# Four-layer dense graph-attention kernel in raw Bass: pre-norm prologue and row-block attention loops on a serial semaphore chain

A Trainium2 kernel in raw Bass, reviewed for correctness before it was run.

## The reference

~~~python
import numpy as np
import jax
import jax.numpy as jnp
def _softmax(x, axis=-1):
    return jax.nn.softmax(x, axis=axis)
def _gelu(x):
    return jax.nn.gelu(x, approximate=True)
def _silu(x):
    return jax.nn.silu(x)
def _sigmoid(x):
    return jax.nn.sigmoid(x)
def _layernorm(x, axis=-1, eps=1e-5):
    m = jnp.mean(x, axis=axis, keepdims=True)
    v = jnp.var(x, axis=axis, keepdims=True)
    return (x - m) / jnp.sqrt(v + eps)
def _scatter_add(tgt, idx, src, axis=0):
    return tgt.at[idx].add(src)
def _segment_sum(src, seg, n):
    return jax.ops.segment_sum(src, seg, n)
kernel_name = 'mk_adj_preln_d4_adj_256_5be0ea'
def setup_inputs(seed: int = 0):
    np.random.seed(seed)
    _w = jnp.asarray
    def _rec_inputs():
        import jax
        import jax.numpy as jnp
        _gk = jax.random.key(seed)
        x = -0.000929 + 1 * jax.random.normal(jax.random.fold_in(_gk, 1), (4096, 256), jnp.float32)
        _a = jax.random.bernoulli(jax.random.fold_in(_gk, 2), 0.000976562, (4096, 4096))
        _a = jnp.logical_or(_a, jnp.swapaxes(_a, -1, -2))
        _a = jnp.logical_or(_a, jnp.eye(4096, dtype=bool))
        adj = _a.astype(jnp.int32)
        return x, adj
    x, adj = _rec_inputs()
    def _L0_gnn_setup():
        import jax, jax.numpy as jnp
        import numpy as np
        N, IN_DIM, OUT_DIM, HEADS = (4096, 256, 256, 4)
        HEAD_DIM = OUT_DIM // HEADS
        key = jax.random.key(seed)
        k1, k2, k3, k4 = jax.random.split(key, 4)
        h = jax.random.normal(k1, (N, IN_DIM), dtype=jnp.float32)
        adj = jax.random.randint(k2, (N, N), 0, 2).astype(jnp.int32)
        idx = jnp.arange(N)
        adj = adj.at[idx, idx].set(1)
        W = jax.random.normal(k3, (IN_DIM, OUT_DIM), dtype=jnp.float32) / np.sqrt(IN_DIM).astype(np.float32)
        a = jax.random.normal(k4, (HEADS, 2 * HEAD_DIM), dtype=jnp.float32) * 0.1
        return {'h': h, 'adj': adj, 'W': W, 'a': a}
    _L0_gnn_all = _L0_gnn_setup()
    _L0_gnn_in = {k: v for k, v in _L0_gnn_all.items() if k in ('W', 'a', )}
    del _L0_gnn_all
    def _L1_gnn_setup():
        import jax, jax.numpy as jnp
        import numpy as np
        NEG_INF = -9000000000000000.0
        key = jax.random.key(seed)
        k1, k2, k3, k4 = jax.random.split(key, 4)
        N, F = (8192, 256)
        node = jax.random.normal(k1, (N, F), dtype=jnp.float32)
        adj = jax.random.randint(k2, (N, N), 0, 2, dtype=jnp.int32)
        W = jax.random.normal(k3, (F, F), dtype=jnp.float32) * (1.0 / np.sqrt(F))
        a = jax.random.normal(k4, (2 * F, 1), dtype=jnp.float32) * (1.0 / np.sqrt(F))
        return {'node': node, 'adj': adj, 'W': W, 'a': a}
    _L1_gnn_all = _L1_gnn_setup()
    _L1_gnn_in = {k: v for k, v in _L1_gnn_all.items() if k in ('W', 'a', )}
    del _L1_gnn_all
    def _L2_gnn_setup():
        import jax, jax.numpy as jnp
        import numpy as np
        IN_FEATURES = 256
        OUT_FEATURES = 256
        HEADS = 4
        F_HEAD = OUT_FEATURES // HEADS
        N = 4096
        key = jax.random.key(seed)
        k_adj, k_in, k_w, k_phi = jax.random.split(key, 4)
        adj = jax.random.randint(k_adj, (N, N), 0, 2, dtype=jnp.int32)
        x = jax.random.normal(k_in, (N, IN_FEATURES), dtype=jnp.float32)
        lim_w = float(np.sqrt(6.0 / (IN_FEATURES + F_HEAD)))
        weights = jax.random.uniform(k_w, (HEADS, IN_FEATURES, F_HEAD), jnp.float32, -lim_w, lim_w)
        biases = jnp.zeros((HEADS, F_HEAD), jnp.float32)
        lim_p = float(np.sqrt(6.0 / (2 * F_HEAD + 1)))
        phis = jax.random.uniform(k_phi, (HEADS, 2 * F_HEAD, 1), jnp.float32, -lim_p, lim_p)
        return {'adj': adj, 'input': x, 'weights': weights, 'biases': biases, 'phis': phis}
    _L2_gnn_all = _L2_gnn_setup()
    _L2_gnn_in = {k: v for k, v in _L2_gnn_all.items() if k in ('weights', 'biases', 'phis', )}
    del _L2_gnn_all
    def _L3_gnn_setup():
        import jax, jax.numpy as jnp
        import numpy as np
        NHEAD = 4
        HEAD_DIM = 64
        def _split_heads(t):
            N = t.shape[0]
            return t.reshape(N, NHEAD, HEAD_DIM).transpose(1, 0, 2)
        key = jax.random.key(seed)
        ks = jax.random.split(key, 8)
        N, D = (8192, 256)
        s = 1.0 / np.sqrt(D)
        return {'x': jax.random.normal(ks[0], (N, D), dtype=jnp.float32), 'edge': jax.random.randint(ks[1], (N, N), 0, 2, dtype=jnp.int32), 'Wq': jax.random.normal(ks[2], (D, D), dtype=jnp.float32) * s, 'bq': jax.random.normal(ks[3], (D,), dtype=jnp.float32) * 0.01, 'Wk': jax.random.normal(ks[4], (D, D), dtype=jnp.float32) * s, 'bk': jax.random.normal(ks[5], (D,), dtype=jnp.float32) * 0.01, 'Wv': jax.random.normal(ks[6], (D, D), dtype=jnp.float32) * s, 'bv': jax.random.normal(ks[7], (D,), dtype=jnp.float32) * 0.01}
    _L3_gnn_all = _L3_gnn_setup()
    _L3_gnn_in = {k: v for k, v in _L3_gnn_all.items() if k in ('Wq', 'bq', 'Wk', 'bk', 'Wv', 'bv', )}
    del _L3_gnn_all
    return {
        "x": x,
        "adj": adj,
        "L0_gnn_W": _L0_gnn_in["W"],
        "L0_gnn_a": _L0_gnn_in["a"],
        "L1_gnn_W": _L1_gnn_in["W"],
        "L1_gnn_a": _L1_gnn_in["a"],
        "L2_gnn_weights": _L2_gnn_in["weights"],
        "L2_gnn_biases": _L2_gnn_in["biases"],
        "L2_gnn_phis": _L2_gnn_in["phis"],
        "L3_gnn_Wq": _L3_gnn_in["Wq"],
        "L3_gnn_bq": _L3_gnn_in["bq"],
        "L3_gnn_Wk": _L3_gnn_in["Wk"],
        "L3_gnn_bk": _L3_gnn_in["bk"],
        "L3_gnn_Wv": _L3_gnn_in["Wv"],
        "L3_gnn_bv": _L3_gnn_in["bv"],
    }
def reference(x, adj, L0_gnn_W, L0_gnn_a, L1_gnn_W, L1_gnn_a, L2_gnn_weights, L2_gnn_biases, L2_gnn_phis, L3_gnn_Wq, L3_gnn_bq, L3_gnn_Wk, L3_gnn_bk, L3_gnn_Wv, L3_gnn_bv):
    import jax
    import jax.numpy as jnp
    def _L0_gnn_ref(h, adj, W, a):
        import jax, jax.numpy as jnp
        import numpy as np
        N, IN_DIM, OUT_DIM, HEADS = (4096, 256, 256, 4)
        HEAD_DIM = OUT_DIM // HEADS
        n = h.shape[0]
        heads, two_d = a.shape
        d = two_d // 2
        Wh = (h @ W).reshape(n, heads, d)
        s_i = jnp.einsum('nhd,hd->nh', Wh, a[:, :d])
        s_j = jnp.einsum('nhd,hd->nh', Wh, a[:, d:])
        e = s_i[:, None, :] + s_j[None, :, :]
        e = jax.nn.leaky_relu(e, negative_slope=0.2)
        e = jnp.where((adj == 0)[:, :, None], -jnp.inf, e)
        alpha = jax.nn.softmax(e, axis=1)
        out = jnp.einsum('ijh,jhd->ihd', alpha, Wh).reshape(n, heads * d)
        return jax.nn.elu(out)
    def _L1_gnn_ref(node, adj, W, a):
        import jax, jax.numpy as jnp
        import numpy as np
        NEG_INF = -9000000000000000.0
        h = node @ W
        Fdim = W.shape[0]
        s1 = h @ a[:Fdim, 0]
        s2 = h @ a[Fdim:, 0]
        e = jax.nn.leaky_relu(s1[:, None] + s2[None, :], negative_slope=0.01)
        e = jnp.where(adj > 0, e, jnp.float32(NEG_INF))
        att = jax.nn.softmax(e, axis=1)
        return h + att @ node
    def _L2_gnn_ref(adj, input, weights, biases, phis):
        import jax, jax.numpy as jnp
        import numpy as np
        IN_FEATURES = 256
        OUT_FEATURES = 256
        HEADS = 4
        F_HEAD = OUT_FEATURES // HEADS
        N = 4096
        x_prime = jnp.einsum('nd,hdf->hnf', input, weights) + biases[:, None, :]
        phi_src = phis[:, :F_HEAD, 0]
        phi_dst = phis[:, F_HEAD:, 0]
        s_src = jnp.einsum('hnf,hf->hn', x_prime, phi_src)
        s_dst = jnp.einsum('hnf,hf->hn', x_prime, phi_dst)
        S = s_src[:, :, None] + s_dst[:, None, :]
        S = jax.nn.leaky_relu(S, negative_slope=0.2)
        mask = adj.astype(jnp.float32) + jnp.eye(N, dtype=jnp.float32) > 0
        S_masked = jnp.where(mask[None, :, :], S, jnp.float32(-1000000000.0))
        attention = jax.nn.softmax(S_masked, axis=-1)
        h = jnp.einsum('hij,hjf->hif', attention, x_prime)
        h_concat = jnp.transpose(h, (1, 0, 2)).reshape(N, HEADS * F_HEAD)
        return h_concat
    def _L3_gnn_ref(x, edge, Wq, bq, Wk, bk, Wv, bv):
        import jax, jax.numpy as jnp
        import numpy as np
        NHEAD = 4
        HEAD_DIM = 64
        def _split_heads(t):
            N = t.shape[0]
            return t.reshape(N, NHEAD, HEAD_DIM).transpose(1, 0, 2)
        q = _split_heads(x @ Wq + bq)
        k = _split_heads(x @ Wk + bk)
        v = _split_heads(x @ Wv + bv)
        mask = (edge.T.astype(jnp.float32) - 1.0) * 10000.0
        scores = jnp.einsum('hnd,hmd->hnm', q, k) / np.sqrt(HEAD_DIM)
        scores = scores + mask[None, :, :]
        attn = jax.nn.softmax(scores, axis=-1)
        ctx = jnp.einsum('hnm,hmd->hnd', attn, v)
        return ctx.transpose(1, 0, 2).reshape(x.shape[0], NHEAD * HEAD_DIM)
    h = jnp.maximum(_layernorm(x, axis=-1), 0.0)
    x = x + _L0_gnn_ref(h, adj, L0_gnn_W, L0_gnn_a)
    h = jnp.maximum(_layernorm(x, axis=-1), 0.0)
    x = x + _L1_gnn_ref(h, adj, L1_gnn_W, L1_gnn_a)
    h = jnp.maximum(_layernorm(x, axis=-1), 0.0)
    x = x + _L2_gnn_ref(adj, h, L2_gnn_weights, L2_gnn_biases, L2_gnn_phis)
    h = jnp.maximum(_layernorm(x, axis=-1), 0.0)
    x = x + _L3_gnn_ref(h, adj, L3_gnn_Wq, L3_gnn_bq, L3_gnn_Wk, L3_gnn_bk, L3_gnn_Wv, L3_gnn_bv)
    return x
_drawn_inputs = setup_inputs
def setup_inputs(seed=0):
    import zlib
    import numpy as np
    out = dict(_drawn_inputs(seed))
    spreads = {'L2_gnn_biases': (0.0, 0.1)}
    factors = {'L3_gnn_bq': 64.0, 'L3_gnn_bk': 64.0, 'L3_gnn_bv': 8.0}
    for name, (base, spread) in spreads.items():
        noise = np.random.default_rng([zlib.crc32(name.encode()), seed]).standard_normal(out[name].shape)
        drawn = base * np.exp(spread * noise) if base else spread * noise
        out[name] = jnp.asarray(drawn.astype(out[name].dtype))
    for name, factor in factors.items():
        out[name] = (out[name] * factor).astype(out[name].dtype)
    return out
~~~

## The kernel

A first version; none has passed the check yet.

The kernel computes the four residual graph-attention layers entirely in float32. Each layer loads its weights, then runs a 32-trip prologue that normalises rows, projects them and stages values, scores and transposed q/k in DRAM. A second 32-trip loop then forms one 128-row block of masked softmax attention over all 4096 columns. Every step waits for the step before it, and every engine waits for all final semaphore values at the end of each trip and phase, so single buffers can be reused without further synchronisation.

~~~python
import concourse.bass as bass
from concourse import mybir
from contextlib import ExitStack
F32 = mybir.dt.float32
BF16 = mybir.dt.bfloat16
FP8 = mybir.dt.float8e4
I32 = mybir.dt.int32
ALU = mybir.AluOpType
ACT = mybir.ActivationFunctionType
AX = mybir.AxisListType.X
P = 128
N = 4096
D = 256
T = N // P
SLOTS = 24
KT = 10
EC = KT * P
FW = 1288
EPS = 1e-5
SEG = -1e38
ENGINES = ("sync", "gpsimd", "scalar", "vector", "tensor")
class Layer:
    def __init__(self, n, heads, slope, big):
        self.n, self.heads, self.slope, self.big = n, heads, slope, big
        self.hd = D // heads
LAYERS = [Layer(0, 4, 0.2, 1e30), Layer(1, 1, 0.01, 9e15), Layer(2, 4, 0.2, 1e9), Layer(3, 4, None, None)]
class Sem:
    def __init__(self, handle):
        self.h, self.n = handle, 0
class Queues:
    def __init__(self):
        self.q = {e: [] for e in ENGINES}
    def put(self, eng, fn, *waits, sem=None, by=1):
        self.q[eng].append((fn, waits, sem, by))
        if sem is not None:
            sem.n += by
            return sem, sem.n
    def emit(self, eng, e, i=None, per=None):
        seen = {}
        for fn, waits, sem, by in self.q[eng]:
            for w in waits:
                if w is None:
                    continue
                s, v = w
                if per is None:
                    if seen.get(s, 0) >= v:
                        continue
                    seen[s] = v
                    e.wait_ge(s.h, v)
                else:
                    e.wait_ge(s.h, i * per[s] + v)
            ins = fn(e) if per is None else fn(e, i)
            if sem is not None:
                ins.then_inc(sem.h, by)
def wide(ap, axis, n):
    a = ap.unsqueeze(axis)
    shape = list(a.shape)
    shape[axis] = n
    return a.to_broadcast(shape)
def last_of(*instructions):
    return instructions[-1]
class Dense:
    def __init__(self, nc, ctx, io, sems):
        self.nc, self.io, self.sems = nc, io, sems
        self.phases = []
        sb = lambda n, s, d=F32: ctx.enter_context(nc.sbuf_tensor("d_" + n, s, d))
        dr = lambda n, s: nc.dram_tensor("d_" + n, s, F32).ap()
        self.c16 = sb("c", [P, N])
        self.a16 = sb("a", [P, N])
        self.mk = sb("mk", [P, N])
        self.adj = sb("adj", [P, N], I32)
        self.srow = sb("srow", [P, N])
        self.cols = sb("cols", [P, N])
        self.v = sb("v", [P, T, D])
        self.kt = sb("kt", [P, 2, N])
        self.ident = sb("ident", [P, P])
        self.one = sb("one", [1, P])
        self.rowid = sb("rowid", [P, 1])
        self.wx = sb("wx", [P, 2, 3 * D])
        self.bx = sb("bx", [1, 3 * D])
        self.ab = sb("ab", [P, 2, D])
        self.x = sb("x", [P, D])
        self.h = sb("h", [P, D])
        self.hT = sb("hT", [P, 2, P])
        self.pr = sb("pr", [P, 3 * D])
        self.qT = sb("qT", [P, 2, P])
        self.y = sb("y", [P, D])
        self.st = sb("st", [P, 16])
        self.s = sb("s", [P, 4])
        self.xd = [io["x"]] + [dr(f"x{n}", [N, D]) for n in range(1, 4)] + [io["out"]]
        self.vd, self.hd = dr("vd", [N, D]), dr("hd", [N, D])
        self.sid, self.sjd = dr("sid", [N, 4]), dr("sjd", [4, N])
        self.qd, self.kd = dr("qd", [P, 2, N]), dr("kd", [P, 2, N])
        self.rd = dr("rd", [P, T])
    def begin(self):
        self.Q, self.at, self.before = Queues(), None, {s: s.n for s in self.sems.values()}
    def step(self, eng, fn, dma=False):
        self.at = self.Q.put(eng, fn, self.at, sem=self.sems["dma" if dma else eng], by=16 if dma else 1)
    def end(self, n):
        per = {s: s.n - self.before[s] for s in self.before}
        final = {s: s.n for s in self.before if per[s]}
        for s in self.before:
            s.n = self.before[s] + n * per[s]
        self.phases.append((self.Q, n, per, final))
    def emit(self, eng, e):
        for Q, n, per, final in self.phases:
            if n == 1:
                Q.emit(eng, e)
                for s, v in final.items():
                    e.wait_ge(s.h, v)
            else:
                with e.Fori(0, n) as i:
                    Q.emit(eng, e, i, per)
                    for s, v in final.items():
                        e.wait_ge(s.h, i * per[s] + v)
    def load(self, out, src):
        self.step("scalar", lambda e, i=None: e.dma_start(out, src(i) if callable(src) else src,
                                                       allow_slow_non_contiguous=True), dma=True)
    def store(self, dst, src):
        self.step("scalar", lambda e, i=None: e.dma_start(dst(i) if callable(dst) else dst, src,
                                                       allow_slow_non_contiguous=True), dma=True)
    def rows(self, dram):
        return lambda i: dram[bass.ds(i * P, P), :]
    def weights(self, L):
        io, wx, ab, bx = self.io, self.wx, self.ab, self.bx
        H, hd = L.heads, L.hd
        load_weights(L, io, wx, ab, bx, self.load)
        if L.n == 3:
            return
        for s in (1, 0):
            dst = D + (H if s == 0 else 0)
            self.step("vector", lambda e, i=None, s=s: e.tensor_tensor(
                self.c16[:, 0:2 * D].rearrange("p (k n) -> p k n", k=2), wx[:, :, 0:D],
                wide(ab[:, s, :], 1, 2), ALU.mult))
            self.step("vector", lambda e, i=None, dst=dst: e.tensor_reduce(
                wx[:, :, dst:dst + H], self.c16[:, 0:2 * D].rearrange("p (k h d) -> p k h d", k=2, h=H), AX, ALU.add))
            if L.n == 2:
                self.step("vector", lambda e, i=None, s=s: e.tensor_tensor(
                    self.c16[0:1, 0:D], bx[0:1, 0:D], ab[0:1, s, :], ALU.mult))
                self.step("vector", lambda e, i=None, dst=dst: e.tensor_reduce(
                    bx[0:1, dst:dst + H], self.c16[0:1, 0:D].rearrange("p (h d) -> p h d", h=H), AX, ALU.add))
    def prologue(self, L, ps):
        st, x, h, pr = self.st, self.x, self.h, self.pr
        H = L.heads
        self.begin()
        self.load(x[:], self.rows(self.xd[L.n]))
        self.step("vector", lambda e, i: e.bn_stats(st[:, 0:6], x[:]))
        self.step("vector", lambda e, i: last_of(e.memset(st[:, 15:16], 0.0), e.bn_aggr(st[:, 6:8], st[:, 0:6])))
        self.step("vector", lambda e, i: e.tensor_scalar(st[:, 8:9], st[:, 7:8], EPS, None, ALU.add))
        self.step("scalar", lambda e, i: e.activation(st[:, 9:10], st[:, 8:9], ACT.Sqrt))
        self.step("vector", lambda e, i: e.reciprocal(st[:, 10:11], st[:, 9:10]))
        self.step("vector", lambda e, i: e.tensor_scalar(h[:], x[:], st[:, 6:7], st[:, 10:11], ALU.subtract, ALU.mult))
        self.step("vector", lambda e, i: e.tensor_scalar(h[:], h[:], 0.0, None, ALU.max))
        self.step("tensor", lambda e, i: last_of(*[
            e.transpose(ps[0][:, P * k:P * k + P], h[:, P * k:P * k + P], self.ident[:]) for k in range(2)]))
        self.step("vector", lambda e, i: e.tensor_copy(self.hT[:].rearrange("p k m -> p (k m)"), ps[0][:, 0:D]))
        cols = 3 * D if L.n == 3 else D + 2 * H
        parts = [(0, min(cols, 512), 1)] + ([(512, cols, 2)] if cols > 512 else [])
        for a, b, k in parts:
            def project(e, i, a=a, b=b, k=k):
                for c in range(2):
                    m = e.matmul(ps[k][:, 0:b - a], self.hT[:, c, :], self.wx[:, c, a:b], start=(c == 0),
                                 stop=(c == 1 and L.n < 2))
                if L.n >= 2:
                    m = e.matmul(ps[k][:, 0:b - a], self.one[0:1, :], self.bx[0:1, a:b], start=False, stop=True)
                return m
            self.step("tensor", project)
            self.step("vector", lambda e, i, a=a, b=b, k=k: e.tensor_copy(pr[:, a:b], ps[k][:, 0:b - a]))
        if L.n == 3:
            self.store(self.rows(self.vd), pr[:, 2 * D:3 * D])
            for j, dst in ((0, self.qd), (1, self.kd)):
                self.step("tensor", lambda e, i, j=j: last_of(*[
                    e.transpose(ps[0][:, P * k:P * k + P], pr[:, D * j + P * k:D * j + P * k + P], self.ident[:])
                    for k in range(2)]))
                self.step("vector", lambda e, i: e.tensor_copy(self.qT[:].rearrange("p k m -> p (k m)"), ps[0][:, 0:D]))
                self.store(lambda i, dst=dst: dst[:, :, bass.ds(i * P, P)], self.qT[:])
        else:
            self.store(self.rows(self.vd), h[:] if L.n == 1 else pr[:, 0:D])
            if L.n == 1:
                self.store(self.rows(self.hd), pr[:, 0:D])
            self.store(lambda i: self.sjd[0:H, bass.ds(i * P, P)].rearrange("h p -> p h"), pr[:, D:D + H])
            self.store(lambda i: self.sid[bass.ds(i * P, P), 0:H], pr[:, D + H:D + 2 * H])
        self.end(T)
    def attend(self, L, ps):
        H, hd = L.heads, L.hd
        c16, a16, mk, st, y, x = self.c16, self.a16, self.mk, self.st, self.y, self.x
        self.begin()
        self.load(self.v[:], self.vd.rearrange("(t p) d -> p t d", p=P))
        if L.n == 3:
            self.load(self.kt[:], self.kd)
        self.end(1)
        self.begin()
        V = lambda fn: self.step("vector", fn)
        if L.n == 3:
            self.load(self.adj[:].rearrange("p (t n) -> p t n", t=T),
                      lambda i: self.io["adj"].rearrange("(t p) n -> p t n", p=P)[:, :, bass.ds(i * P, P)])
            V(lambda e, i: e.tensor_copy(c16[:], self.adj[:]))
            for g in range(8):
                self.step("tensor", lambda e, i, g=g: last_of(*[
                    e.transpose(ps[0][:, P * k:P * k + P], c16[:, 512 * g + P * k:512 * g + P * k + P], self.ident[:])
                    for k in range(4)]))
                V(lambda e, i, g=g: e.tensor_scalar(mk[:, 512 * g:512 * g + 512], ps[0][:], -1.0, 10000.0, ALU.add, ALU.mult))
            self.load(self.qT[:], lambda i: self.qd[:, :, bass.ds(i * P, P)])
        else:
            self.load(self.adj[:], self.rows(self.io["adj"]))
            V(lambda e, i: e.tensor_copy(mk[:], self.adj[:]))
            if L.n == 2:
                self.load(self.rowid[:], lambda i: self.rd[:, bass.ds(i, 1)])
                V(lambda e, i: e.scalar_tensor_tensor(mk[:], self.cols[:], self.rowid[:], mk[:], ALU.is_equal, ALU.max))
            V(lambda e, i: e.tensor_scalar(mk[:], mk[:], -1.0, L.big, ALU.add, ALU.mult))
            self.load(self.s[:, 0:H], lambda i: self.sid[bass.ds(i * P, P), 0:H])
        for h in range(H):
            if L.n == 3:
                r = 64 * (h % 2)
                for g in range(8):
                    self.step("tensor", lambda e, i, g=g, r=r, h=h: e.matmul(
                        ps[1][:], self.qT[r:r + 64, h // 2, :], self.kt[r:r + 64, h // 2, 512 * g:512 * g + 512],
                        start=True, stop=True))
                    V(lambda e, i, g=g: e.scalar_tensor_tensor(
                        c16[:, 512 * g:512 * g + 512], ps[1][:], 0.125, mk[:, 512 * g:512 * g + 512], ALU.mult, ALU.add))
            else:
                self.load(self.srow[:], lambda i, h=h: self.sjd[h:h + 1, :].partition_broadcast(P).rearrange("q o n -> q (o n)"))
                V(lambda e, i, h=h: e.tensor_scalar(c16[:], self.srow[:], self.s[:, h:h + 1], None, ALU.add))
                V(lambda e, i: e.scalar_tensor_tensor(c16[:], c16[:], L.slope, c16[:], ALU.mult, ALU.max))
                V(lambda e, i: e.tensor_tensor(c16[:], c16[:], mk[:], ALU.add))
            V(lambda e, i: e.reduce_max(st[:, 0:1], c16[:], AX))
            V(lambda e, i: e.tensor_scalar(st[:, 1:2], st[:, 0:1], -1.0, None, ALU.mult))
            self.step("scalar", lambda e, i: e.activation(c16[:], c16[:], ACT.Exp, bias=st[:, 1:2], accum_out=st[:, 2:3]))
            for g in range(8):
                self.step("tensor", lambda e, i, g=g: last_of(*[
                    e.transpose(ps[2][:, P * k:P * k + P], c16[:, 512 * g + P * k:512 * g + P * k + P], self.ident[:])
                    for k in range(4)]))
                V(lambda e, i, g=g: e.tensor_copy(a16[:, 512 * g:512 * g + 512], ps[2][:]))
            self.step("tensor", lambda e, i, h=h: last_of(*[
                e.matmul(ps[3][:, 0:hd], a16[:, P * k:P * k + P], self.v[:, k, hd * h:hd * h + hd],
                         start=(k == 0), stop=(k == T - 1)) for k in range(T)]))
            V(lambda e, i: e.reciprocal(st[:, 3:4], st[:, 2:3]))
            V(lambda e, i, h=h: e.tensor_scalar(y[:, hd * h:hd * h + hd], ps[3][:, 0:hd], st[:, 3:4], None, ALU.mult))
        self.load(x[:], self.rows(self.xd[L.n]))
        if L.n == 0:
            V(lambda e, i: e.tensor_scalar(self.h[:], y[:], 0.0, None, ALU.min))
            self.step("scalar", lambda e, i: e.activation(self.h[:], self.h[:], ACT.Exp))
            V(lambda e, i: e.scalar_tensor_tensor(x[:], y[:], 0.0, x[:], ALU.max, ALU.add))
            V(lambda e, i: e.scalar_tensor_tensor(x[:], self.h[:], -1.0, x[:], ALU.add, ALU.add))
        else:
            V(lambda e, i: e.tensor_tensor(x[:], x[:], y[:], ALU.add))
            if L.n == 1:
                self.load(self.h[:], self.rows(self.hd))
                V(lambda e, i: e.tensor_tensor(x[:], x[:], self.h[:], ALU.add))
        self.store(self.rows(self.xd[L.n + 1]), x[:])
        self.end(T)
    def build(self, ps):
        self.begin()
        self.step("gpsimd", lambda e, i=None: e.memset(self.ident[:], 0.0))
        self.step("gpsimd", lambda e, i=None: e.affine_select(
            out=self.ident[:], in_=self.ident[:], compare_op=ALU.not_equal, fill=1.0, base=0,
            pattern=[[-1, P]], channel_multiplier=1))
        self.step("gpsimd", lambda e, i=None: e.memset(self.one[:], 1.0))
        self.step("gpsimd", lambda e, i=None: e.iota(self.c16[:, 0:T], [[P, T]], base=0, channel_multiplier=1,
                                                     allow_small_or_imprecise_dtypes=True))
        self.store(self.rd, self.c16[:, 0:T])
        self.step("gpsimd", lambda e, i=None: e.iota(self.cols[:], [[1, N]], base=0, channel_multiplier=0,
                                                     allow_small_or_imprecise_dtypes=True))
        self.end(1)
        for L in LAYERS:
            self.begin()
            self.weights(L)
            self.end(1)
            self.prologue(L, ps)
            self.attend(L, ps)
def load_weights(L, io, wx, ab, bx, load):
    if L.n == 3:
        for j, w in enumerate("qkv"):
            load(wx[:, :, D * j:D * j + D], io["W" + w].rearrange("(k p) n -> p k n", p=P))
            load(bx[0:1, D * j:D * j + D], io["b" + w].unsqueeze(0))
        return
    if L.n == 2:
        for k in range(2):
            load(wx[:, k, 0:D].rearrange("p (h f) -> p h f", h=4),
                 io["weights"][:, P * k:P * k + P, :].rearrange("h p f -> p h f"))
        load(bx[0:1, 0:D], io["biases"].rearrange("h f -> (h f)").unsqueeze(0))
    else:
        load(wx[:, :, 0:D], io[f"W{L.n}"].rearrange("(k p) n -> p k n", p=P))
    for s in range(2):
        if L.n == 0:
            v = io["a0"][:, 64 * s:64 * s + 64]
        elif L.n == 1:
            v = io["a1"][D * s:D * s + D, :].rearrange("n o -> o n")
        else:
            v = io["phis"][:, 64 * s:64 * s + 64, :].rearrange("h d o -> h (d o)")
        load(ab[:, s, :].rearrange("p (h d) -> p h d", h=L.heads), v.partition_broadcast(P))
def program(nc, x, adj, W0, a0, W1, a1, weights, biases, phis, Wq, bq, Wk, bk, Wv, bv, out):
    io = dict(x=x, adj=adj, W0=W0, a0=a0, W1=W1, a1=a1, weights=weights, biases=biases, phis=phis,
              Wq=Wq, bq=bq, Wk=Wk, bk=bk, Wv=Wv, bv=bv, out=out)
    with ExitStack() as ctx:
        ps = [ctx.enter_context(nc.psum_tensor(f"ps{n}", [P, 512], F32)) for n in range(8)]
        sems = {n: Sem(ctx.enter_context(nc.semaphore("g_" + n))) for n in ENGINES + ("dma",)}
        with ExitStack() as own:
            general = Dense(nc, own, io, sems)
            general.build(ps)
        block = ctx.enter_context(nc.Block())
        @block.gpsimd
        def _(e):
            general.emit("gpsimd", e)
        @block.scalar
        def _(e):
            general.emit("scalar", e)
        @block.vector
        def _(e):
            general.emit("vector", e)
        @block.tensor
        def _(e):
            general.emit("tensor", e)
_INS = ["x", "adj", "L0_gnn_W", "L0_gnn_a", "L1_gnn_W", "L1_gnn_a", "L2_gnn_weights", "L2_gnn_biases", "L2_gnn_phis",
        "L3_gnn_Wq", "L3_gnn_bq", "L3_gnn_Wk", "L3_gnn_bk", "L3_gnn_Wv", "L3_gnn_bv"]
def kernel(**inputs):
    import numpy as _np
    import concourse.bacc as _bacc
    from concourse import mybir as _mybir
    from concourse.bass_utils import run_bass_kernel_spmd as _run
    nc = _bacc.Bacc("TRN2", target_bir_lowering=False, num_devices=1)
    arrays, args = {}, []
    for name in _INS:
        a = _np.ascontiguousarray(inputs[name])
        arrays[f"in_{name}_dram"] = a
        args.append(nc.dram_tensor(f"in_{name}_dram", a.shape, _mybir.dt.from_np(a.dtype), kind="ExternalInput").ap())
    args.append(nc.dram_tensor("out_0_dram", (4096, 256), _mybir.dt.float32, kind="ExternalOutput").ap())
    program(nc, *args)
    r = _run(nc, [arrays], core_ids=[0])
    return r.results[0]["out_0_dram"]
~~~

## The check

The check is the build for the chip, then a run in the instruction-level simulator with its race detector on. The run must end, and the outputs must be finite and agree with the reference within bounds. The ways it can end:

A. it passes
B. a data race: two accesses to the same memory (SBUF, PSUM or DRAM) that nothing orders, a PSUM bank conflict among them
C. a semaphore race: a wait that different increments can meet, or an increment or clear that is not ordered with a wait and can change what the wait sees
D. deadlock or hang: instructions wait on each other for ever, whether the build finds the cycle, the simulator stops, or the run times out
E. NaN or inf turns up in an output or on the way
F. wrong values: finite, but they differ from the reference by more than the check allows
G. a read of memory that was never written or still holds another tile's data, or an access out of bounds
H. the build refuses the kernel: no space, an operand or instruction that the hardware rules do not allow, or a check of the builder such as low-precision accumulation
I. the chip stops the program with an error

## The review, before the run

**Ordering.** `step` passes `self.at` as the only wait and replaces it with the new (semaphore, value) pair, so each phase is one serial chain, same-engine pairs included. The first step of a phase or trip waits on nothing. However, each of the four engines has already run `e.wait_ge(s.h, i * per[s] + v)` over `final`. Reuse of `c16`, `mk`, `qT`, `x` and of banks `ps[0]` to `ps[3]` is therefore closed, as are the DRAM round trips through `vd`, `sjd`, `sid`, `qd`, `kd` and `xd`.

**Counts.** `v` is recorded on the first trip as `before` plus a local count, and trip i waits for `i * per[s] + v`. `end` sets `s.n = before + n * per`, which is the next phase's base.
- DMAs per trip (prologue plus attention) are 4+8, 5+6, 4+9 and 4+4. That is 44 × 32 × 16 = 22528, plus 368 from one-time loads and stores.
- Nothing clears a semaphore, and only one DMA is in flight at a time, so no partial sum of 16 can satisfy a wait early.

**Steps with several instructions.** Transpose groups and the 32-matmul accumulation increment only on their last instruction. The Trainium skill's TensorE page says matmuls complete in program order, so this is sound. `last_of(e.memset(st[:, 15:16], 0.0), e.bn_aggr(...))` leaves the memset without an increment. Column 15 is never read. The only conflict is the same write on the next trip, behind the in-order `bn_aggr` increment. This needs the race detector to credit in-order completion on VectorE.

**Space.** Six [128, 4096] float32/int32 buffers take 96 KiB, and `v` and `kt` take 32 KiB each. The rest is about 20 KiB, for a total near 180 KiB against the roughly 208 KiB usable (the skill's SBUF page). PSUM is eight one-bank tensors.

**Handles after `own` closes.** SBUF tensors are released before the block emits instructions. Nothing else in the kernel allocates SBUF afterwards, so the addresses stay theirs.

**Layouts.**
- `s=1` (second half of `a`) goes to columns D..D+H, then `sjd`; `s=0` goes to `sid`. This matches row plus column scores in layers 0 to 2.
- Layer 2 also folds bias·phi into `bx`, and K=1 matmuls with `one` add it.
- Layer 1 stores `h` as values and `pr[:, 0:D]` in `hd`, matching `h + att @ node`.
- The layer 3 mask block is `adj[t*128+p, i*128+n]`. Its transpose gives `edge.T`, then (m−1)·10000.
- Head h is at `qT[r:r+64, h // 2]` with r = 64·(h%2), the same as `kt`.
- `a16[:, P*k:]` is [column, row], paired with `v[:, k, ...]`, whose rows are k·128+p.

**Uninitialised reads.** `wx` and `bx` are filled over every column used: 264, 258, 264 and 768. `sjd` is read only in rows below H. Each PSUM copy covers exactly the columns written.

**Hardware rules.** Matmul outputs are at most 512 float32 columns. Transposes are float32 to float32. No VectorE instruction has two PSUM inputs. Two-SBUF-input VectorE instructions all start at partition 0. GpSimd touches only SBUF.

**Numerics.** Masked scores are −1e30, −9e15, −1e9 or −10000 off and finite. The maximum is subtracted before `Exp`. The input sets the adjacency diagonal, so every row has an unmasked entry, and with the maximum subtracted every row sum is at least about 1. `max(slope*x, x)` is leaky ReLU, and ELU is max(y,0) + exp(min(y,0)) − 1.

**Least trusted place.** The unincremented memset beside `bn_aggr` comes first, because it depends on the detector's ordering model. Next is what the builder accepts: positional `tensor_reduce(..., AX, ALU.add)`, element-wise DMAs under `allow_slow_non_contiguous`, and about a hundred register-valued waits per loop body. None of these shows a concrete fault in the code.

Chances: A 0.66, B 0.08, C 0.04, D 0.03, E 0.02, F 0.04, G 0.02, H 0.10, I 0.01.

Forecast: A

## The result

The version passed the check.

## Why

No earlier try and no run with a part left out is shown. The pass says the whole holds. The reasons below come from the code.

**The chain inside a trip.** `self.at = self.Q.put(eng, fn, self.at, ...)` gives each step after the first one wait, on the completion of the step before it. It does so on the same engine too, so VectorE read-after-write pairs are covered. `ps[0]` to `ps[3]` are never touched by two engines at once. A step that skipped `self.at` would have left, for example, the copy out of `ps[2]` unordered with the next four transposes (not run).

**Counts across trips.** `put` records a value on top of the base in `before`. `emit` waits for `i * per[s] + v`, and `end` sets the next base with `n * per[s]`.

Layer 0 as an example for the DMA semaphore:
- The build phase adds 16, the weights 48, the prologue 32 × 64 = 2048 and the `v` load 16, which gives 2128.
- An attention trip has 8 DMAs, or 128. The `adj` load of trip 0 ends at 2144 and the trip ends at 2256.
- The `adj` load of trip 1 ends at 2272, which is 128 + 2144.

Had `end` added `per[s]` once instead of `n` times, every wait in the phase after a loop would have been met too early (not run).

**Boundaries.** `begin` sets `self.at` to None, so the first step of a phase or trip waits on nothing. The loop over `final` makes each engine wait for the full counts first.

For much of the buffer reuse the cumulative counts would order the accesses anyway. At least one place has only the final wait. The `iota` into `self.cols` is the last step of the build phase, and the next step is a weight load with no wait on it. The layer 2 read of `self.cols[:]` comes much later but waits on other semaphores. Without the final wait on the gpsimd count nothing would order that pair (not run).

**Steps of several instructions.** `last_of` puts the increment on the last instruction only. Transposes and matmuls complete in program order, so the last one stands for the group. In `last_of(e.memset(st[:, 15:16], 0.0), e.bn_aggr(...))` the memset writes column 15, while `bn_aggr` uses columns 0 to 7. No line reads column 15. The run shows that the detector accepts this, not by which rule. Had `bn_aggr` read the memset's column, the pair would have had no wait between them.

**Accumulation.** Each group opens with `start=(c == 0)` or `start=(k == 0)`, or is a single score matmul of layer 3 with `start=True`, with one group open per bank. The bias matmul has `start=False`. With `start=True` there, the projection in layers 2 and 3 would have been lost (not run).

**Values.** The loop `for s in (1, 0)` sends the second half of `a` to columns D to D+H, which go to `sjd`, and the first half to `sid`. Swapping them would exchange row and column scores. Layer 3 transposes the block `adj[t*128+p, i*128+n]`, which gives `edge.T`. The row sum from `accum_out=st[:, 2:3]` must have come out right in the simulator over all heads and trips, so old contents of that column do not enter it there.

**Not settled.** The margin to the bounds is not shown, nor which of the final waits the detector would have missed.

## On a chip

The ordering should carry over, since each step waits for the completion of the one before it, or at a boundary for the final counts, and matmuls complete in program order by the Trainium skill's "TensorE: Matmul & The Clock Gate" page. Open are the numerical margin, because the chip's `Exp` and `Sqrt` are table fits whose agreement with the simulator is not shown, and the run time of a fully serial program. Nothing shown is a run on a chip.

## The review in hindsight

The forecast was right. The deciding step was the pair of paragraphs "Ordering" and "Counts": one chain through `self.at`, a final wait on each of the four engines, and a base advanced by `n * per`. The totals of 22528 and 368 are what the code gives.

Two weak spots remain. The review says the final waits are why reuse of the buffers "is therefore closed". For many buffers the cumulative counts already order the accesses, and a pair that truly needs a final wait, the `iota` into `self.cols` against its layer 2 read, is not named.

It also passes over `accum_out=st[:, 2:3]`. The prologue's `bn_stats` writes the same column, and each head reuses it. Whether the accumulator starts fresh decides every softmax sum, so it deserved a line under numerics.

The place it trusted least, the memset beside `bn_aggr`, was worked out correctly: disjoint columns, and one of them never read.

## What to carry to other kernels

In a program that runs as one serial chain, look first where the chain is cut: the first step of each phase and trip, and the wait that stands in for the missing link. Work one semaphore through two trips and one phase change with real numbers, checking that the base moves by the trip count times the per-trip count. Where one increment covers several instructions, check that they complete in order and, outside a group of matmuls or transposes, that they touch disjoint columns, as the memset and `bn_aggr` do here. An increment on the last matmul of a group is sound because matmuls complete in program order.
